# A change to a kernel

A Trainium2 kernel in raw Bass. Each change is traced through the code before it is run; then its result is given, and at the end why.

## The inputs

The reference program's inputs, by name, type and shape:

~~~text
L0_attn_x: float32 [2, 1024, 256]
L0_attn_W_K: float32 [16, 128, 256]
L0_attn_W_Q: float32 [16, 128, 256]
L0_attn_W_V: float32 [16, 128, 256]
L0_attn_W_O: float32 [256, 2048]
L0_ffn_router_weight: float32 [32, 256]
L0_ffn_e_score_correction_bias: float32 [32]
L0_ffn_gate_proj: float32 [32, 128, 256]
L0_ffn_up_proj: float32 [32, 128, 256]
L0_ffn_down_proj: float32 [32, 256, 128]
L0_ffn_shared_gate: float32 [256, 256]
L0_ffn_shared_up: float32 [256, 256]
L0_ffn_shared_down: float32 [256, 256]
~~~

## The kernel

This version passes the check below. Parts that the changes do not touch are left out, as marked.

~~~python
import concourse.bass as bass
import numpy as np
from concourse import mybir
from contextlib import ExitStack
F32 = mybir.dt.float32
F32R = mybir.dt.float32r
BF16 = mybir.dt.bfloat16
ALU = mybir.AluOpType
ACT = mybir.ActivationFunctionType
AX = mybir.AxisListType
P = 128
B, S, D = 2, 1024, 256
H, DH = 16, 128
E, I, SI = 32, 128, 256
G, TOPG, TOPK = 8, 4, 8
# ... lines 16 to 19 left out
ND = D // P
NT = S // P
NQ = 512
NC = S // NQ
BC = NQ // P
PAIRS = H // 2
EX = E + SI // I
# ... lines 27 to 36 left out
MIDDLE = """
# ... lines 38 to 56 left out
def items(order):
    return [(w[0], *(int(i) for i in w[1:].split(".")), *([0] * ("." not in w))) for w in order.split()]
PROJ = [(1, "q", 0), (1, "k", 0), (1, "q", 1), (1, "k", 1),
        (0, "q", 0), (0, "k", 0), (0, "q", 1), (0, "k", 1)] + [(None, "v", n) for n in range(NT // 2)]
NX = len(PROJ)
X_OWN = 4
ROWS = 2 * NT
TRS = 2 * (BC + NT)
BANKED = TRS + 2 * 2 * NC
NP = B * PAIRS
STATS, APPLY = 2 * BC + 1, BC + 4
TILES = 96
PT = TILES // 2
# ... lines 70 to 78 stand in the diff
TASKS = [("s", 0, NT), ("m", 0, PT), ("m", 1, PT), ("s", 1, NT)]
TAIL = 36
COMBINE = NT + PT + 6
YQ, XQ, GATHERS = 4, 4, 64
SCATTER_FROM, GATHER_FROM = 15, 15 + NT * TOPK // 2
def task(g):
    for what, b, n in TASKS:
        if g < n:
            return what, b, g
# ... lines 88 to 93 left out
def after_attention():
# ... lines 95 to 99 left out
    for n in range(TAIL):
        step = step_items(n)
        for at in (1, 3) if n < 12 else (2,):
            if extra:
                step.insert(at, extra.pop(0))
# ... lines 105 to 122 left out
START, PAIR, MIDDLE = items(START), items(PAIR), items(MIDDLE)
# ... lines 124 to 129 left out
def walk(order):
    count = {"TW": 0, "V": 0, "XYLMQJZ": 0}
    for kind, k, n in order:
# ... lines 133 to 141 left out
    return sum(kind in "XYLMQJZ" for kind, _, _ in order)
# ... lines 143 to 153 left out
def each_pair(engine, pair, unroll_from=NP, loop_to=NP):
    for first, end, order, x_before in RUNS:
        b = first // PAIRS
        if end - first == 1 or first >= unroll_from:
            for p in range(first, end):
                pair(b, p, order, (p - first) * NX + x_before)
        else:
            with engine.Fori(first, min(end, loop_to) if first < loop_to else end) as p:
                pair(b, p, order, (p - first) * NX + x_before)
            for p in range(loop_to, end) if first < loop_to else ():
                pair(b, p, order, (p - first) * NX + x_before)
def pow_count(q):
    return sum(5 if n in NEWTON else 1 for n in range(q))
def apply_count(q):
    return sum(BC if n in NEWTON else APPLY for n in range(q))
# ... lines 169 to 176 left out
def layer(nc, x, w_a, w_b, w_o, router, bias, experts, out):
    with ExitStack() as ctx:
        build(nc, ctx, x, w_a, w_b, w_o, router, bias, experts, out)
def build(nc, ctx, x, w_a, w_b, w_o, router, bias, experts, out):
    def sb(name, shape, dt=F32, until=ctx):
# ... lines 182 to 188 stand in the diff
    xT_lo = sb("xT_lo", [P, ND, B * S], F32R)
    ident, ident_bf = sb("ident", [P, P]), sb("ident_bf", [P, P], BF16)
    causal = sb("causal", [P, P], BF16)
    zero, neg_half = sb("zero", [P, 1]), sb("neg_half", [P, 1])
    xn = sb("xn", [P, NT, D])
# ... lines 194 to 196 left out
    raw_a, a_hi, a_lo = sb("raw_a", [P, 1024]), sb("a_hi", [P, 1024], F32R), sb("a_lo", [P, 1024], F32R)
# ... lines 198 to 200 left out
    rw, bias_bc = sb("router_w", [P, ND, E]), sb("bias_bc", [P, E])
    rw_hi, rw_lo = sb("router_hi", [P, ND, E], F32R), sb("router_lo", [P, ND, E], F32R)
# ... lines 203 to 222 left out
    expT_b1, counts_b1 = raw_a[0:E, :], raw_b[:, 0:(NT + 1) * E]
    with ExitStack() as attention:
        prob = [sb(f"prob{c}", [P, BC, NQ * (c + 1)], F32, attention) for c in range(NC)]
        pT_hi = [sb(f"pT_hi{n}", [P, NQ], F32R, attention) for n in range(3)]
        pT_lo = [sb(f"pT_lo{n}", [P, NQ], F32R, attention) for n in range(3)]
        split_to = [sb(f"split_to{n}", [P, 2 * GU + 2 * D], F32R, attention) for n in range(2)]
        raw = [sb(f"raw{n}", [P, GU + D], F32, attention) for n in range(2)]
# ... lines 230 to 237 left out
        raw_o = sb("raw_o", [P, 2, D], F32, attention)
        o_hi = [sb(f"o_hi{a}", [P, D], F32R, attention) for a in range(2)]
        o_lo = [sb(f"o_lo{a}", [P, D], F32R, attention) for a in range(2)]
        pL_hi, pL_lo = [sb(w, [P, 2 * P], F32R, attention) for w in ("pL_hi", "pL_lo")]
        z_hi, z_lo = [sb(w, [P, NQ], F32R, attention) for w in ("z_hi", "z_lo")]
    with ExitStack() as routing:
        sb("below_split", [P, 6 * S + 6 * NQ], F32, routing)
        room_b0 = [sb(f"room{n}", [P, S], F32, routing) for n in range(3)]
# ... lines 246 to 264 stand in the diff
    rooms = [[r[:, :] for r in room_b0], [r[:, :] for r in room_b1]]
    rank_parts = [[rooms[b][1][:, n * NQ:(n + 1) * NQ].rearrange("p (t g h) -> p t g h", g=G, h=G)
                   for n in range(2)] for b in range(B)]
    expT, counts = [expT_b0[:, :], expT_b1], [counts_b0[:, :], counts_b1]
# ... lines 269 to 273 left out
    ps_s = [ctx.enter_context(nc.psum_tensor(f"ps_s{n}", [P, S], F32)) for n in range(2)]
    ps_t = [ctx.enter_context(nc.psum_tensor(f"ps_t{n}", [P, NQ], F32)) for n in range(2)]
    ps_z = ctx.enter_context(nc.psum_tensor("ps_z", [P, NQ], F32))
    ps_x = ctx.enter_context(nc.psum_tensor("ps_x", [P, NQ], F32))
    ps_gu = [ps_s[n][:, 0:NQ] for n in range(2)]
    ps_xT = [ps_s[n][:, NQ:] for n in range(2)]
    ps_hT = ps_t[0][:, 0:D]
    ps_y = [ps_t[1][:, :], ps_z[:, :]]
    s_const, s_load = sem("const"), [sem(f"load{n}") for n in range(B * NT // 2)]
    s_in, s_router = sem("in"), sem("router")
    s_raw_a, s_raw_b = sem("raw_a"), sem("raw_b")
    s_raw_o = [sem(f"raw_o{a}") for a in range(2)]
    s_stats, s_pow, s_apply = sem("stats"), sem("pow"), sem("apply")
    s_a, s_b, s_v1 = sem("split_a"), sem("split_b"), sem("split_v1")
    s_o = [sem(f"split_o{a}") for a in range(2)]
    s_pool = sem("pool_hi")
    s_scores, s_max, s_exp = sem("scores"), sem("max"), sem("exp")
    s_bank, s_hi, s_bank_free = sem("bank"), sem("pT_hi"), sem("bank_free")
    s_pv = sem("pv")
    s_x, s_x_hi, s_x_free = sem("x"), sem("x_hi"), sem("x_free")
    s_z_hi, s_z_lo = sem("z_hi"), sem("z_lo")
    s_inv = sem("inv_sum")
    s_route, s_seen, s_slots, s_tables = sem("route"), sem("seen"), sem("slots"), sem("tables")
# ... lines 297 to 304 stand in the diff
    s_ys = [sem(f"ys{n}") for n in range(YQ)]
    s_yg, s_acc = [sem(f"yg{n}") for n in range(GATHERS)], sem("acc")
    s_need = sem("need")
    s_out = [sem(f"out{b}") for b in range(B)]
    EXP0, BANK0, PV0, X0, O0 = 2, 2, 3, 1, 1
    WS0, YS0 = 16, 16
# ... lines 311 to 317 left out
    X_TOKENS = X0 + X_LAST + count_of(LAST, ("Y", 2 * NC - 1, ND - 1)) + 1
    def y_done(b, t):
        return 2 * NT + b * TILES + t
    block = ctx.enter_context(nc.Block())
    @block.sync
    def _(sp):
        for n in range(B * NT // 2):
            b, t = divmod(2 * n, NT)
            sp.dma_start(acc[:, 2 * n:2 * n + 2, :],
                         x[b, t * P:(t + 2) * P, :].rearrange("(t p) d -> p t d", p=P))\
                .then_inc(s_load[n], 16)
# ... lines 329 to 412 stand in the diff
            sp.wait_ge(s_acc, b * NT * TOPK + done)
            sp.dma_start(out[b, t * P:(t + 2) * P, :].rearrange("(t p) d -> p t d", p=P),
                         acc[:, 2 * n:2 * n + 2, :]).then_inc(s_out[b], 16)
        for b in range(B):
            sp.wait_ge(s_out[b], 16 * NT // 2)
        for n in range(YQ):
            sp.wait_ge(s_ys[n], YS0 + 16 * B * PT // 2 // YQ)
    @block.gpsimd
    def _(pool):
# ... lines 422 to 427 left out
        for m in (ident, ident_bf):
            pool.affine_select(out=m[:, :], in_=m[:, :], compare_op=ALU.not_equal, fill=1.0,
                               base=0, pattern=[[-1, P]], channel_multiplier=1).then_inc(s_const, 1)
        pool.affine_select(out=causal[:, :], in_=causal[:, :], compare_op=ALU.is_ge, fill=MASKED,
# ... lines 432 to 435 left out
        def split(hi, lo, src, count, done):
            pool.tensor_tensor(hi, src, zero[:, 0:1].to_broadcast([P, src.shape[-1]]),
                               ALU.add).then_inc(s_pool, 1)
            pool.wait_ge(s_pool, count + 1)
            pool.tensor_tensor(lo, src, hi.bitcast(F32), ALU.subtract).then_inc(done, 1)
        def power(q):
            pool.wait_ge(s_stats, (q + 1) * STATS)
            k, own = q % 2, pow_count(q)
# ... lines 444 to 448 left out
            pool.wait_ge(s_pow, own + 1)
            pool.tensor_tensor(tmp[:, k, :], inv[:, k, :], inv[:, k, :], ALU.mult).then_inc(s_pow, 1)
            pool.wait_ge(s_pow, own + 2)
            pool.tensor_tensor(tmp2[:, k, :], tmp[:, k, :], var[:, k, :], ALU.mult).then_inc(s_pow, 1)
            pool.wait_ge(s_pow, own + 3)
            pool.tensor_scalar(tmp[:, k, :], tmp2[:, k, :], -0.5, 1.5, ALU.mult, ALU.add).then_inc(s_pow, 1)
            pool.wait_ge(s_pow, own + 4)
            pool.tensor_tensor(scale[:, k, :], inv[:, k, :], tmp[:, k, :], ALU.mult).then_inc(s_pow, 1)
        def split_a(count):
            for part in range(2):
                at = slice(part * 512, (part + 1) * 512)
# ... lines 460 to 489 left out
        pool.affine_select(out=tri[:, :], in_=tri[:, :], compare_op=ALU.is_gt, fill=0.0,
                           base=0, pattern=[[1, P]], channel_multiplier=-1).then_inc(s_const, 1)
        pool.affine_select(out=below[:, :, :], in_=below[:, :, :], compare_op=ALU.is_gt, fill=0.0,
                           base=0, pattern=[[1, E], [-1, E]], channel_multiplier=0).then_inc(s_const, 1)
        pool.affine_select(out=earlier[:, :, :], in_=earlier[:, :, :], compare_op=ALU.is_gt, fill=0.0,
                           base=0, pattern=[[1, G], [-1, G]], channel_multiplier=0).then_inc(s_const, 1)
        def split_v1(p, count, x_before):
            pool.wait_ge(s_x_free, x_before + X0)
            pool.wait_ge(s_pv, PV0 + p * TRS)
            split(flat(v_hi[1]), flat(v_lo[1]), flat(v_raw), count, s_v1)
        def split_o1(p, count):
# ... lines 501 to 510 stand in the diff
                xs[b], bass.IndirectOffsetOnAxis(ap=slots[b][:, t, k:k + 1], axis=0),
                xn[:, t, :], None).then_inc(s_xs[b], 16)
        def paced_scatters(p, values, done):
            for n, v in enumerate(values):
                pool.wait_ge(s_pv, PV0 + p * TRS + v)
                scatter(0, (p - PAIRS - 3) * 16 + done + n)
# ... lines 517 to 524 stand in the diff
                split_a(n)
                n += 2
                if order is MIDDLE:
                    power(2)
                    power(3)
                elif order is ROUTE:
# ... lines 531 to 543 stand in the diff
            dispatching = not early and p >= PAIRS + 3
            if dispatching:
                if p == PAIRS + 3:
                    pool.wait_ge(s_slots, 1)
                    pool.wait_ge(s_zeroed, 16 * B * PAIRS)
# ... lines 549 to 551 left out
            split(b_hi[:, :], b_lo[:, :], raw_b[:, :], n, s_b)
            if dispatching:
                paced_scatters(p, range(5, 13), 3)
            pool.wait_ge(s_raw_o[0], 16 * p + 32)
            pool.wait_ge(s_pv, PV0 + p * TRS + t_count(2, 0) + 1)
            split(o_hi[0][:, :], o_lo[0][:, :], raw_o[:, 0, :], n + 1, s_o[0])
# ... lines 558 to 566 stand in the diff
        def behind_task(g):
            pool.wait_ge(s_y, 2 * g + 2)
        def gather(b, i):
            t, k = gathered(i)
            n = (b * NT * TOPK + i) % GATHERS
            pool.indirect_dma_start(
                yg[n], None, xs[b],
                bass.IndirectOffsetOnAxis(ap=slots[b][:, t, k:k + 1], axis=0)).then_inc(s_yg[n], 16)
# ... lines 575 to 594 left out
    def _(pe):
        pe.sem_inc(s_pv, PV0)
        pe.wait_ge(s_const, 8)
        def three(to, w_hi, w_lo, m_hi, m_lo, start, stop, joins=False):
            pe.matmul(to, w_hi, m_hi, start=start, stop=False, skip_group_check=joins)
            pe.matmul(to, w_hi, m_lo, start=False, stop=False, skip_group_check=joins)
            return pe.matmul(to, w_lo, m_hi, start=False, stop=stop, skip_group_check=joins)
        def transpose_xn(q, d, bank):
            for t in range(BC):
                pe.wait_ge(s_apply, apply_count(q + 1) - BC + t + 1)
                last = pe.transpose(bank[:, t * P:(t + 1) * P],
                                    xn[:, q % NC * BC + t, d * P:(d + 1) * P], ident[:, :])
            last.then_inc(s_x, 1)
        def project(b, n, bank, weights):
            a, what, part = PROJ[n]
            if a == 1:
                pe.wait_ge(s_b, weights)
                w_hi, w_lo = b_hi, b_lo
            else:
                pe.wait_ge(s_a, weights)
                w_hi, w_lo = a_hi, a_lo
            if what == "v":
                for j in range(2):
                    t = b * S + (2 * part + j) * P
                    for d in range(ND):
                        m = slice(512 + d * 2 * DH, 512 + (d + 1) * 2 * DH)
                        last = three(bank[:, j * 2 * DH:(j + 1) * 2 * DH],
                                     xT_hi[:, d, t:t + P], xT_lo[:, d, t:t + P],
                                     w_hi[:, m], w_lo[:, m], d == 0, d == ND - 1)
            else:
                at = 0 if what == "q" else ND * DH
                t = b * S + part * NQ
                for d in range(ND):
                    w = slice(at + d * DH, at + (d + 1) * DH)
                    last = three(bank[:, :], w_hi[:, w], w_lo[:, w], xT_hi[:, d, t:t + NQ],
                                 xT_lo[:, d, t:t + NQ], d == 0, d == ND - 1)
            last.then_inc(s_x, 1)
        def scores(a, r, row, x_need):
# ... lines 633 to 635 left out
            to = ps_s[r % 2]
            pe.matmul(to[:, r * P:(r + 1) * P], ident_bf[:, :], causal[:, :], start=True, stop=False,
                      skip_group_check=True)
            for k0 in range(0, width(r), NQ):
                k1 = max(min(width(r), k0 + NQ), k0 + 2 * P)
                diagonal = k0 <= r * P < k1
                last = three(to[:, k0:k1], q_hi[a][:, q], q_lo[a][:, q], k_hi[a][:, k0:k1],
                             k_lo[a][:, k0:k1], not diagonal, True, diagonal)
            last.then_inc(s_scores, 1)
        def transpose(c, n, bank, use, rows):
            pe.wait_ge(s_bank_free, use + BANK0 - 1)
            pe.wait_ge(s_exp, rows + EXP0)
            for j in range(max(n - c * BC, 0), BC):
                last = pe.transpose(bank[:, j * P:(j + 1) * P], prob[c][:, j, n * P:(n + 1) * P],
                                    ident[:, :])
            last.then_inc(s_bank, 1)
        def times_v(a, c, n, t, t_use):
# ... lines 653 to 659 left out
            three(ps_z[:, q0:], v_hi[a][:, n, :], v_lo[a][:, n, :], m_hi, m_lo, n == 0,
                  n == (c + 1) * BC - 1).then_inc(s_pv, 1)
        def project_out(a, n, bank, use, chunk, weights):
            pe.wait_ge(s_bank_free, use + BANK0 - 1)
            pe.wait_ge(s_z_lo, chunk)
            pe.wait_ge(s_o[a], weights)
            for j in range(2):
                q = slice((2 * n + j) * P, (2 * n + j + 1) * P)
                last = three(bank[:, j * D:(j + 1) * D], z_hi[:, q], z_lo[:, q],
                             o_hi[a][:, :], o_lo[a][:, :], True, True)
            last.then_inc(s_bank, 1)
# ... lines 671 to 687 left out
        def logits(b, c, to):
            at = slice(b * S + c * NQ, b * S + (c + 1) * NQ)
            for d in range(ND):
                last = three(to[0:E, :], rw_hi[:, d, :], rw_lo[:, d, :], xT_hi[:, d, at],
                             xT_lo[:, d, at], d == 0, d == ND - 1)
            last.then_inc(s_x, 1)
        def transpose_scores(to, b):
            for t in range(NT):
                last = pe.transpose(to[:, t * E:(t + 1) * E], expT[b][:, t * P:(t + 1) * P],
                                    ident[0:E, 0:E])
            last.then_inc(s_x, 1)
        def count_ranks(b):
            pe.wait_ge(s_seen, b + 1)
            pe.matmul(ps_x[:, 0:NT * E], ones[:, :], seen[:, 0:NT, :].rearrange("p t e -> p (t e)"),
                      start=True, stop=False)
            pe.matmul(ps_x[:, 0:NT * E], tri[:, :], flat(chosen), start=False, stop=True)
            pe.matmul(ps_x[:, NT * E:(NT + 1) * E], ones[:, :], seen[:, NT, :],
# ... lines 705 to 711 stand in the diff
                word = pe.value_load(owners[b][0:1, w:w + 1], min_val=0, max_val=2 ** (WORD + 4) - 1)
                at_tile["word"], at_tile["expert"] = word, pe.snap(word & (E - 1))
            else:
                at_tile["expert"] = pe.snap(at_tile["expert"] + (at_tile["growth"] & 1), min_val=0,
                                            max_val=E - 1)
            at_tile["growth"] = at_tile["word"] >> (5 + n)
            return at_tile["expert"]
        def gate_up(g):
            what, b, i = task(g)
# ... lines 721 to 751 stand in the diff
            u = g - NT
            if u % 2 == 0:
                pe.wait_ge(s_xq[u // 2 % XQ], 16 * (u // 2 // XQ) + 16)
            for j in range(2):
                for d in range(ND):
                    at = (j * ND + d) * P
                    last = pe.transpose(ps_xT[u % 2][:, at:at + P],
                                        xq[u // 2 % XQ][:, u % 2 * 2 + j, d * P:(d + 1) * P], ident[:, :])
            last.then_inc(s_xT, 1)
        def transpose_h(g):
            if g == 0:
                pe.wait_ge(s_bank_free, BANK0 + NP * BANKED)
# ... lines 764 to 766 left out
            for j in range(2):
                last = pe.transpose(ps_hT[:, j * I:(j + 1) * I], h[g % 2][:, j * I:(j + 1) * I], ident[:, :])
            last.then_inc(s_hT, 1)
        def down(g):
            what, _, _ = task(g)
            if g == NTASK - 1:
                pe.wait_ge(s_hT_out, g + 1)
            if g == 0:
                pe.wait_ge(s_bank_free, BANK0 + NP * BANKED)
            elif g == 1:
                pe.wait_ge(s_z_lo, NP * 4)
# ... lines 778 to 781 left out
            for j in range(2):
                at = slice(j * I, (j + 1) * I)
                to = ps_y[g % 2][:, 0:D] if what == "s" else ps_y[g % 2][:, j * D:(j + 1) * D]
                last = pe.matmul(to, hT[g % 2][:, at], downs[g][j],
                                 start=what == "m" or j == 0, stop=what == "m" or j == 1)
                if what == "m":
# ... lines 788 to 794 stand in the diff
            elif kind == "B":
                transpose_h(g)
            elif kind == "C":
                down(g)
            elif kind == "E":
                transpose_rows(g)
        for kind, k, n, m in walk(START):
# ... lines 802 to 806 left out
            elif kind == "X":
                half = 1 if PROJ[k][1] != "v" and PROJ[k][2] == 1 or k >= X_OWN + 6 else 0
                pe.wait_ge(s_x_free, X0 + count_of(START, ("Y", half, ND - 1)) + 1)
# ... lines 810 to 814 left out
        def pair(b, p, order, x_before):
            then = 1 if order is MIDDLE else b
            for kind, k, n, m in walk(order):
                if kind in "XYLMQJZ":
                    pe.wait_ge(s_x_free, x_before + m + X0)
                if kind == "X":
                    own = k < X_OWN
                    project(b if own else then, k, ps_x,
                            p + 1 if own else 2 * (p + 1) + (1 if k < X_OWN + 4 else 2))
                elif kind == "Y":
                    transpose_xn(norm_of(order, k), n, ps_x)
                elif kind == "L":
                    logits(k, n, ps_x)
                elif kind == "M":
                    transpose_scores(ps_x, k)
                elif kind == "Q":
                    count_ranks(k)
                elif kind == "J":
                    pe.wait_ge(s_slots, k + 1)
                    turn(ps_x[0:NT * TOPK, 0:P], best[:, :, :].rearrange("p t k -> p (t k)"), P)
                elif kind == "Z":
                    turn(ps_x[0:1, 0:NT * TOPK], worst[k], NT * TOPK)
                elif kind in "ABCE":
                    moe(kind, k)
                else:
                    attend(kind, k, n, m, p, order, x_before)
        each_pair(pe, pair)
        for kind, g, _ in tail_items():
            moe(kind, g)
    @block.scalar
    def _(act):
        act.dma_start(raw_a[:, :], w_a[0]).then_inc(s_raw_a, 16)
# ... lines 847 to 849 left out
        def xn_high(half, d, bank, use):
            act.wait_ge(s_x, use + 1)
            act.activation(xT_hi[:, d, half * NQ:(half + 1) * NQ], bank[:, :],
                           ACT.Copy).then_inc(s_x_hi, 1)
        def project(n, bank, use):
            a, what, part = PROJ[n]
            act.wait_ge(s_x, use + 1)
            if what == "v":
# ... lines 858 to 860 left out
                act.activation(v_hi[0][:, t, :], src[:, 0], ACT.Copy).then_inc(s_x_hi, 1)
# ... lines 862 to 864 left out
            else:
                act.activation(k_hi[a][:, part * NQ:(part + 1) * NQ], bank[:, :],
                               ACT.Copy).then_inc(s_x_hi, 1)
# ... lines 868 to 873 left out
        def attend(kind, k, n, m, p):
# ... lines 875 to 879 left out
            elif kind == "T":
                t = t_count(k, n)
                act.wait_ge(s_bank, p * BANKED + m + 1)
                act.wait_ge(s_pv, p * TRS + t + PV0 - 2)
                j = max(n - c * BC, 0)
                to = pL_hi[:, P:] if j == BC - 1 else pT_hi[t % 3][:, j * P:]
                act.activation(to, ps_t[m % 2][:, j * P:], ACT.Copy).then_inc(s_hi, 1)
            elif kind == "V" and n == (c + 1) * BC - 1:
                act.wait_ge(s_pv, p * TRS + m + PV0 + 1)
                act.activation(z_hi[:, :], ps_z[:, :], ACT.Copy).then_inc(s_z_hi, 1)
        def load_rows(q):
# ... lines 891 to 893 left out
            act.dma_start(xq[q % XQ], xs[b][i * NQ:(i + 1) * NQ, :].rearrange("(t p) d -> p t d", p=P))\
                .then_inc(s_xq[q % XQ], 16)
        def rows_due(u):
            q = u // 2 + XQ
            if u % 2 == 0 or q >= B * PT // 2 or PT // 2 <= q < PT // 2 + XQ - 2:
                return []
            return range(PT // 2, q + 1) if q == PT // 2 + XQ - 2 else [q]
        def store_rows(q):
            b, i = divmod(q, PT // 2)
            act.wait_ge(s_y_out, 2 * q + 2)
            act.dma_start(xs[b][i * NQ:(i + 1) * NQ, :].rearrange("(t p) d -> p t d", p=P),
                          yq[q % YQ].rearrange("p (t d) -> p t d", d=D)).then_inc(s_ys[q % YQ], 16)
        def moe(kind, g):
            what, b, i = task(g)
            u = g - NT
            if kind == "A":
                act.wait_ge(s_gu, g + 1)
# ... lines 911 to 913 left out
                if g == 0:
                    for q in range(XQ):
                        load_rows(q)
            elif kind == "B":
                act.wait_ge(s_hT, g + 1)
                if g >= 2:
                    act.wait_ge(s_y, 2 * g - 2)
                act.activation(hT[g % 2], ps_hT, ACT.Copy).then_inc(s_hT_out, 1)
                if 3 <= u <= B * PT + 1 and u % 2:
                    store_rows(u // 2 - 1)
            elif kind == "C" and what == "m":
                act.wait_ge(s_y, 2 * g + 2)
                q = u // 2
                if q >= YQ and u % 2 == 0:
                    act.wait_ge(s_ys[q % YQ], YS0 + 16 * (q // YQ))
# ... lines 929 to 937 stand in the diff
            bank = [ps_x, ps_z][(m or 0) % 2]
            if kind == "Y":
                xn_high(k, n, bank, m)
# ... lines 941 to 944 left out
        def pair(_, p, order, x_before):
            for kind, k, n, m in walk(order):
                if kind == "X":
                    project(k, ps_x, x_before + m)
                elif kind == "Y":
                    xn_high(k, n, ps_x, x_before + m)
                elif kind == "L":
                    act.wait_ge(s_x, x_before + m + 1)
                    act.activation(expT[k][:, n * NQ:(n + 1) * NQ], ps_x[0:E, :], ACT.Exp,
                                   scale=-1.0).then_inc(s_x_hi, 1)
                elif kind == "M":
                    act.wait_ge(s_x, x_before + m + 1)
                    act.activation(flat(score), ps_x[:, 0:NT * E], ACT.Copy).then_inc(s_x_hi, 1)
                elif kind == "Q":
                    act.wait_ge(s_x, x_before + m + 1)
                    act.activation(counts[k], ps_x[:, 0:(NT + 1) * E], ACT.Copy).then_inc(s_x_hi, 1)
                elif kind == "J":
                    act.wait_ge(s_x, x_before + m + 1)
                    act.activation(worst_by[k], ps_x[0:NT * TOPK, 0:P], ACT.Copy).then_inc(s_x_hi, 1)
                elif kind == "Z":
                    act.wait_ge(s_x, x_before + m + 1)
                    act.activation(worst_row[k], ps_x[0:1, 0:NT * TOPK], ACT.Copy).then_inc(s_x_hi, 1)
                elif kind in "ABCE":
                    moe(kind, k)
                elif kind in "RTVW":
                    attend(kind, k, n, m, p)
        each_pair(act, pair)
        for kind, g, _ in tail_items():
# ... lines 973 to 975 left out
    def _(dve):
        dve.sem_inc(s_bank_free, BANK0)
        dve.sem_inc(s_x_free, X0)
        def norm(q, stage):
# ... lines 980 to 982 left out
            if stage < 2:
                own = q * STATS
                for t in range(2 * stage, 2 * stage + 2):
                    dve.bn_stats(stats[:, k, t, :], acc[:, tile + t, :]).then_inc(s_stats, 1)
                if stage == 1:
                    dve.wait_ge(s_stats, own + BC)
                    for t in range(BC):
                        dve.bn_aggr(mv[:, k, t, :], stats[:, k, t, :]).then_inc(s_stats, 1)
                    dve.wait_ge(s_stats, own + 2 * BC)
# ... lines 992 to 994 left out
            if stage == 2:
                own = apply_count(q)
                dve.wait_ge(s_pow, pow_count(q + 1))
                if q not in NEWTON:
                    dve.tensor_tensor(tmp[:, k, :], inv[:, k, :], inv[:, k, :],
                                      ALU.mult).then_inc(s_apply, 1)
                    dve.wait_ge(s_apply, own + 1)
                    dve.tensor_tensor(tmp2[:, k, :], tmp[:, k, :], var[:, k, :],
                                      ALU.mult).then_inc(s_apply, 1)
                    dve.wait_ge(s_apply, own + 2)
                    dve.tensor_scalar(tmp[:, k, :], tmp2[:, k, :], -0.5, 1.5, ALU.mult, ALU.add)\
                        .then_inc(s_apply, 1)
                    dve.wait_ge(s_apply, own + 3)
                    dve.tensor_tensor(scale[:, k, :], inv[:, k, :], tmp[:, k, :],
                                      ALU.mult).then_inc(s_apply, 1)
                    dve.wait_ge(s_apply, own + 4)
            for t in range(2 * stage - 4, 2 * stage - 2):
                dve.tensor_scalar(xn[:, q % NC * BC + t, :], acc[:, tile + t, :], mv[:, k, t, 0:1],
                                  scale[:, k, t:t + 1], ALU.subtract, ALU.mult).then_inc(s_apply, 1)
        def xn_low(half, d, bank, use):
            at = slice(half * NQ, (half + 1) * NQ)
            dve.wait_ge(s_x_hi, use + 1)
            dve.tensor_tensor(xT_lo[:, d, at], bank[:, :], xT_hi[:, d, at].bitcast(F32),
                              ALU.subtract).then_inc(s_x_free, 1)
        def project(n, bank, use):
            a, what, part = PROJ[n]
            dve.wait_ge(s_x_hi, use + 1)
            if what == "v":
                src = bank[:, :].rearrange("p (t a h) -> p a t h", t=2, a=2)
                t = slice(2 * part, 2 * part + 2)
                dve.tensor_tensor(v_lo[0][:, t, :], src[:, 0], v_hi[0][:, t, :].bitcast(F32),
                                  ALU.subtract).then_inc(s_x_free, 1)
            elif what == "q":
                at = slice(part * NQ, (part + 1) * NQ)
                dve.scalar_tensor_tensor(q_lo[a][:, at], bank[:, :], DH ** -0.5,
                                         q_hi[a][:, at].bitcast(F32), ALU.mult,
                                         ALU.subtract).then_inc(s_x_free, 1)
            else:
                at = slice(part * NQ, (part + 1) * NQ)
                dve.tensor_tensor(k_lo[a][:, at], bank[:, :], k_hi[a][:, at].bitcast(F32),
                                  ALU.subtract).then_inc(s_x_free, 1)
# ... lines 1036 to 1039 left out
        def attend(kind, k, n, m, b, p):
# ... lines 1041 to 1045 left out
            elif kind == "T":
                t = t_count(k, n)
                j = max(n - c * BC, 0)
                hi = pL_hi[:, P:] if j == BC - 1 else pT_hi[t % 3][:, j * P:]
                lo = pL_lo[:, P:] if j == BC - 1 else pT_lo[t % 3][:, j * P:]
                dve.wait_ge(s_hi, p * TRS + t + 1)
                dve.tensor_tensor(lo, ps_t[m % 2][:, j * P:], hi.bitcast(F32),
                                  ALU.subtract).then_inc(s_bank_free, 1)
                if n == 0:
                    dve.reciprocal(inv_sum[:, c, :], row_sum[:, c, :]).then_inc(s_inv, 1)
            elif kind == "V" and n == (c + 1) * BC - 1:
                dve.wait_ge(s_z_hi, p * 4 + k + 1)
                dve.tensor_tensor(z_lo[:, :], ps_z[:, :], z_hi[:, :].bitcast(F32),
                                  ALU.subtract).then_inc(s_z_lo, 1)
            elif kind == "W":
                dve.wait_ge(s_bank, p * BANKED + m + 1)
                dve.wait_ge(s_inv, p * 4 + k + 1)
                for j in range(2):
                    q = 2 * n + j
                    to = acc[:, b * NT + c * BC + q, :]
                    last = dve.scalar_tensor_tensor(
                        to, ps_t[m % 2][:, j * D:(j + 1) * D], inv_sum[:, c, q:q + 1],
                        to, ALU.mult, ALU.add)
                last.then_inc(s_bank_free, 1)
# ... lines 1070 to 1078 left out
        def route(b, stage):
# ... lines 1080 to 1093 left out
            elif stage == 2:
                step(dve.tensor_tensor(group[:, :, :], group[:, :, :], pair_a[:, :, :], ALU.max))
                ready()
                step(dve.tensor_tensor(group[:, :, :], group[:, :, :], pair_b[:, :, :], ALU.max))
# ... lines 1098 to 1104 stand in the diff
                this = group[:, :, :].unsqueeze(3).to_broadcast([P, NT, G, G])
                step(dve.tensor_tensor(above, other, this, ALU.is_gt),
                     dve.tensor_tensor(level, other, this, ALU.is_equal))
            elif stage == 4:
# ... lines 1109 to 1143 left out
        def dispatch(b, stage):
# ... lines 1145 to 1180 left out
            elif stage < 13:
# ... lines 1182 to 1184 left out
                same, part = [r.rearrange("p (t k e) -> p t k e", k=TOPK, e=E) for r in room[0:2]]
# ... lines 1186 to 1193 left out
            else:
# ... lines 1195 to 1202 left out
                if stage == 18:
# ... lines 1204 to 1212 left out
                    dve.tensor_tensor(owners[b][:, :], bits[:, :],
                                      owner[:, :].rearrange("p (w i) -> p w i", i=WORD)[:, :, 0],
                                      ALU.add).then_inc(s_tables, 1)
        written = {}
        def last_write(b, t, signal, count):
            if (b, t) in written:
                dve.wait_ge(*written[b, t])
            written[b, t] = signal, count
        def moe(kind, g):
            what, b, i = task(g)
# ... lines 1223 to 1231 left out
            elif kind == "C" and what == "s":
                if g == 0:
                    dve.wait_ge(s_bank_free, BANK0 + NP * BANKED)
                dve.wait_ge(s_y, 2 * g + 2)
                last_write(b, i, s_y_add, b * NT + i + 1)
# ... lines 1237 to 1245 stand in the diff
            dve.wait_ge(s_yg[at % GATHERS], 16 * (at // GATHERS) + 16)
            last_write(b, t, s_acc, at + 1)
            to = acc[:, b * NT + t, :]
            dve.scalar_tensor_tensor(to, yg[at % GATHERS], ck[b][:, t, k:k + 1], to,
                                     ALU.mult, ALU.add).then_inc(s_acc, 1)
        for kind, k, n, m in walk(START):
# ... lines 1252 to 1262 left out
        def pair(b, p, order, x_before):
            for kind, k, n, m in walk(order):
                if kind == "N":
                    if n == 0 and order is LAST and k >= NC:
                        use = count_of(order, ("W", k, 1)) + 1
                        dve.wait_ge(s_bank_free, BANK0 + p * BANKED + use)
                    if n == 2 and order is LAST and k == NC:
                        dve.wait_ge(s_xs[0], 16 * NT * TOPK)
                    norm(norm_of(order, k), n)
                elif kind == "X":
                    project(k, ps_x, x_before + m)
                elif kind == "Y":
                    xn_low(k, n, ps_x, x_before + m)
                elif kind == "L":
                    dve.wait_ge(s_x_hi, x_before + m + 1)
                    part = expT[k][:, n * NQ:(n + 1) * NQ]
                    dve.tensor_scalar(part, part, 1.0, None, ALU.add).then_inc(s_x_free, 1)
                elif kind == "M":
                    dve.wait_ge(s_x_hi, x_before + m + 1)
                    dve.reciprocal(flat(score), flat(score)).then_inc(s_x_free, 1)
                elif kind == "G":
                    route(k, n)
                elif kind == "K":
                    dispatch(k, n)
                elif kind == "Q":
                    dve.wait_ge(s_x_hi, x_before + m + 1)
                    dve.tensor_tensor(rooms[k][0][:, 0:E * NT].rearrange("p (e j) -> p e j", j=NT),
                                      counts[k][:, NT * E:].unsqueeze(2).to_broadcast([P, E, NT]),
                                      thr[:, :].unsqueeze(1).to_broadcast([P, E, NT]),
                                      ALU.is_gt).then_inc(s_x_free, 1)
                elif kind == "J":
                    dve.wait_ge(s_x_hi, x_before + m + 1)
                    dve.tensor_reduce(worst[k], worst_by[k], AX.X, ALU.min).then_inc(s_x_free, 1)
                elif kind == "Z":
                    dve.wait_ge(s_x_hi, x_before + m + 1)
                    step(dve.tensor_reduce(worst_of[k], worst_row[k].rearrange("p (t k) -> p k t", k=TOPK),
                                           AX.X, ALU.min))
                    ready()
                    dve.tensor_scalar(need[k][:, :], worst_of[k], -1.0, BIG,
                                      ALU.mult, ALU.add).then_inc(s_x_free, 1)
                elif kind in "ABCE":
                    moe(kind, k)
                else:
                    attend(kind, k, n, m, b, p)
        each_pair(dve, pair)
        for kind, k, n in tail_items():
# ... lines 1309 to 1312 left out
def kernel(**inputs):
# ... lines 1314 to 1322 left out
    second = [w[1::2].reshape(PAIRS, P, ND * DH) for w in (wq, wk)]
    v2 = wv.reshape(PAIRS, 2, P, ND, DH).transpose(0, 2, 3, 1, 4).reshape(PAIRS, P, ND * 2 * DH)
    wo = a["L0_attn_W_O"].reshape(D, H, DH).transpose(1, 2, 0)
    def shared(w):
# ... lines 1327 to 1349 left out
~~~

## The check

Each version is built for the chip and then run in the instruction-level simulator with its race detector on. The run must end, and the outputs must be finite and agree with the reference within bounds. A version can fail by a data race, a semaphore race, a deadlock, NaN or inf, wrong values, a read of memory that it has not written, or a refusal by the build. The simulator fills memory that was never written with NaN and refuses most reads of bytes that still belong to an earlier tile.

## Change 1, to the kernel above

~~~diff
--- before.py
+++ after.py
@@ -70,9 +70,9 @@
 WORD = 16
 BIG = 16384.0
 GU = 2 * ND * I
-RING, WC = 8, 2 * GU
-PRE, WITH_PRE = 6, 5
-PRE_LAST = EX - PRE * WITH_PRE
+RING, WC = 8, GU + D
+NSH = SI // I
+WITH_PRE = 5
 NEWTON = range(NC, B * NC + 2)
 NS = B * NT
 NTASK = NS + B * PT
@@ -182,7 +182,7 @@
         return until.enter_context(nc.sbuf_tensor(name, shape, dt))
     def sem(name):
         return ctx.enter_context(nc.semaphore("s_" + name))
-    ws = nc.dram_tensor("ws", [EX, P, 2 * GU], F32, kind="Internal").ap()
+    ws = nc.dram_tensor("ws", [NSH, P, 2 * GU], F32, kind="Internal").ap()
     xs = [nc.dram_tensor(f"xs_{b}", [TILES * P, D], F32, kind="Internal").ap() for b in range(B)]
     acc = sb("acc", [P, B * NT, D])
     xT_hi = sb("xT_hi", [P, ND, B * S], F32R)
@@ -246,19 +246,19 @@
         counts_b0 = sb("counts", [P, (NT + 1) * E], F32, routing)
         expT_b0 = sb("expT", [E, S], F32, routing)
     below_ring = sb("below_ring", [P, 12 * D])
-    ring_cols = sb("ring", [P, RING * WC], F32R)
-    down_cols = sb("ring_down", [P, RING * D])
-    ring_down = [down_cols[:, n * D:(n + 1) * D] for n in range(RING)]
+    ring_cols = sb("ring", [P, RING * WC])
     ring = [ring_cols[:, n * WC:(n + 1) * WC] for n in range(RING)]
-    later = sb("later", [P, 6 * D])
+    shared_gu = [sb(f"shared_gu{n}", [P, 2 * GU], F32R)[:, :] for n in range(NSH)]
+    shared_down = [sb(f"shared_down{n}", [P, D])[:, :] for n in range(NSH)]
+    later = sb("later", [P, 12 * D])
     with ExitStack() as routing:
         room_b1 = [sb(f"late_room{n}", [P, S], F32, routing) for n in range(3)]
-    yg = [sb(f"yg{n}", [P, D])[:, :] for n in range(24)]
+    yg = [sb(f"yg{n}", [P, D])[:, :] for n in range(20)]
     yg += [t[:, d, n * D:(n + 1) * D].bitcast(F32) for t in (xT_hi, xT_lo) for d in range(ND) for n in range(S // D)]
-    yg += [t[:, n * D:(n + 1) * D] for t, count in ((later, 6), (below_ring, 12), (raw_a, 4)) for n in range(count)]
+    yg += [t[:, n * D:(n + 1) * D] for t, count in ((later, 12), (below_ring, 12), (raw_a, 4)) for n in range(count)]
     yg += [xn[:, t, :] for t in range(NT)]
     xq = [sb(f"xq{n}", [P, 4, D])[:, :, :] for n in range(XQ)]
-    xs_hi, xs_lo = [[t[:, n * NQ:(n + 1) * NQ] for n in range(2)] for t in (a_hi, a_lo)]
+    xsT = [sb(f"xsT{n}", [P, NQ])[:, :] for n in range(2)]
     sg, h = [[sb(f"{w}{n}", [P, 2 * I])[:, :] for n in range(2)] for w in ("sg", "h")]
     hT = [sb(f"hT{n}", [P, 2 * I])[:, :] for n in range(2)]
     yq = [sb(f"yq{n}", [P, 4 * D])[:, :] for n in range(YQ)]
@@ -297,8 +297,8 @@
     s_zeroed, s_xs = sem("zeroed"), [sem(f"xs{b}") for b in range(B)]
     s_raw, s_pre = [sem(f"raw{n}") for n in range(2)], sem("pre_split")
     s_ws = [sem(f"ws{n}") for n in range(2)]
-    s_ring, s_w = [sem(f"ring{n}") for n in range(RING)], sem("weights")
-    s_xq, s_xT, s_xs_hi, s_xs_lo = [sem(f"xq{n}") for n in range(XQ)], sem("xT"), sem("xs_hi"), sem("xs_lo")
+    s_ring, s_w, s_shared = [sem(f"ring{n}") for n in range(RING)], sem("weights"), sem("shared")
+    s_xq, s_xT, s_xsT = [sem(f"xq{n}") for n in range(XQ)], sem("xT"), sem("xsT")
     s_gu, s_silu, s_h = sem("gu"), sem("silu"), sem("h")
     s_hT, s_hT_out = sem("hT"), sem("hT_out")
     s_y, s_y_out, s_y_add = sem("y"), sem("y_out"), sem("y_add")
@@ -329,84 +329,72 @@
         sp.dma_start(rw[:, :, :], router).then_inc(s_in, 16)
         sp.dma_start(bias_bc[:, :], bias.partition_broadcast(P)).then_inc(s_in, 16)
         for n in range(2):
-            sp.dma_start(raw[n][:, 0:GU], experts[n][:, 0:GU]).then_inc(s_raw[n], 16)
+            sp.dma_start(raw[n][:, 0:GU], experts[E + n][:, 0:GU]).then_inc(s_raw[n], 16)
             sp.sem_inc(s_ws[n], WS0)
         sp.wait_ge(s_const, CONSTS)
-        def store_split(e, p, k, last):
-            sp.wait_ge(s_pre, p * PRE + k + 1)
-            sp.dma_start(ws[e], split_to[k % 2][:, 0:2 * GU].bitcast(F32)).then_inc(s_ws[k % 2], 16)
-            if not last:
-                sp.dma_start(raw[k % 2][:, 0:GU], experts[e + 2][:, 0:GU]).then_inc(s_raw[k % 2], 16)
-        def pair(p, now, then, count, fill):
+        def store_split(k):
+            sp.wait_ge(s_pre, k + 1)
+            sp.dma_start(ws[k], split_to[k][:, 0:2 * GU].bitcast(F32)).then_inc(s_ws[k], 16)
+        def pair(p, now, then, storing, fill):
             sp.wait_ge(s_a, 2 * (p + 1))
             if then is not None:
                 sp.dma_start(raw_a[:, :], w_a[then]).then_inc(s_raw_a, 16)
-            if count:
-                store_split(p * PRE, p, 0, False)
+            if storing:
+                store_split(0)
             sp.wait_ge(s_o[1], p + O0)
             sp.dma_start(raw_o[:, 1, :], w_o[now * 2 + 1]).then_inc(s_raw_o[1], 16)
-            for k in range(1, min(count, 3)):
-                store_split(p * PRE + k, p, k, count < PRE and k >= count - 2)
+            if storing:
+                store_split(1)
             sp.wait_ge(s_b, p + 1)
             if then is not None:
                 sp.dma_start(raw_b[:, :], w_b[then]).then_inc(s_raw_b, 16)
             sp.wait_ge(s_o[0], p + 1)
             if then is not None:
                 sp.dma_start(raw_o[:, 0, :], w_o[then * 2]).then_inc(s_raw_o[0], 16)
-            for k in range(3, count):
-                store_split(p * PRE + k, p, k, count < PRE and k >= count - 2)
             if fill:
                 for rows in xs:
                     to = rows.rearrange("(i t p) d -> i p t d", i=PAIRS, p=P)[now]
                     sp.dma_start(to, flat(taken).unsqueeze(1).to_broadcast([P, TILES // PAIRS, D]))\
                         .then_inc(s_zeroed, 16)
         with sp.Fori(0, WITH_PRE) as i:
-            pair(i, i, i + 1, PRE, True)
+            pair(i, i, i + 1, False, True)
         for p in range(WITH_PRE, PAIRS):
-            pair(p, p, (p + 1) % PAIRS, PRE_LAST * (p == WITH_PRE), True)
+            pair(p, p, (p + 1) % PAIRS, p == WITH_PRE, True)
         with sp.Fori(0, PAIRS - 1) as i:
-            pair(PAIRS + i, i, i + 1, 0, False)
-        pair(NP - 1, PAIRS - 1, None, 0, False)
-        def relay(idx):
-            sp.wait_ge(s_ring[(idx - 2) % RING], 32 * (idx // RING) + 32)
+            pair(PAIRS + i, i, i + 1, False, False)
+        pair(NP - 1, PAIRS - 1, None, False, False)
+        def relay(e):
+            sp.wait_ge(s_ring[e % RING], 16 * (e // RING) + 16)
             sp.sem_inc(s_w, 1)
         def again(place):
-            slot = (-1 - place) % RING
-            loads = sum((idx - 2) % RING == slot for idx in range(2 + E))
-            sp.wait_ge(s_ring[slot], 32 * (loads + place // RING))
+            sp.wait_ge(s_ring[(-1 - place) % RING], 16 * (E // RING + place // RING))
             sp.sem_inc(s_w, 1)
-        def load(slot, which):
-            sp.dma_start(ring[slot].bitcast(F32), ws[which]).then_inc(s_ring[slot], 16)
-            sp.dma_start(ring_down[slot], experts[which][:, GU:]).then_inc(s_ring[slot], 16)
+        def load(e):
+            sp.dma_start(ring[e % RING], experts[e]).then_inc(s_ring[e % RING], 16)
         def until_done(b, e):
             until = sp.value_load(ends[b][0:1, e:e + 1], min_val=0, max_val=TILES)
             sp.wait_ge(s_y, until + y_done(b, 0))
-        for idx in range(2 + E):
-            if idx == 0:
-                sp.wait_ge(s_tables, 1)
-            elif idx == 2:
-                relay(1)
-                sp.wait_ge(s_pv, PV0 + NP * TRS)
-            elif RING <= idx < RING + 2:
-                sp.wait_ge(s_y, y_done(0, 0))
-            elif idx >= RING + 2:
-                until_done(0, idx - 2 - RING)
-            load((idx - 2) % RING, E + idx if idx < 2 else idx - 2)
-            if idx not in (0, 2):
-                relay(idx - 1)
-        relay(2 + E - 1)
+        sp.wait_ge(s_tables, 1)
+        for n in range(NSH):
+            sp.wait_ge(s_ws[n], WS0 + 16)
+            sp.dma_start(shared_gu[n].bitcast(F32), ws[n]).then_inc(s_shared, 16)
+            sp.dma_start(shared_down[n], experts[E + n][:, GU:]).then_inc(s_shared, 16)
+        sp.wait_ge(s_pv, PV0 + NP * TRS)
+        for e in range(E):
+            if e >= RING:
+                until_done(0, e - RING)
+            load(e)
+            if e > 0:
+                relay(e - 1)
+        relay(E - 1)
         for place in range(RING, E):
             if place == RING:
                 sp.wait_ge(s_tables, 2)
             until_done(1, E - 1 - (place - RING))
-            load((-1 - place) % RING, E - 1 - place)
+            load(E - 1 - place)
             if place > RING:
                 again(place - 1)
-        for n in range(2):
-            until_done(1, E - 1 - (E + n - RING))
-            load((-1 - E - n) % RING, E + n)
-            again(E + n - 1)
-        again(E + 1)
+        again(E - 1)
         for n in range(B * NT // 2):
             b, t = divmod(2 * n, NT)
             done = NT * TOPK - NT + t + 2
@@ -501,10 +489,9 @@
             pool.wait_ge(s_raw_o[1], 16 * p + 16)
             pool.wait_ge(s_bank, p * BANKED + 1)
             split(o_hi[1][:, :], o_lo[1][:, :], raw_o[:, 1, :], count, s_o[1])
-        def pre_split(p, k, count):
-            pool.wait_ge(s_raw[k % 2], 16 * (PRE // 2 * p + k // 2) + 16)
-            pool.wait_ge(s_ws[k % 2], 16 * (PRE // 2 * p + k // 2) + WS0)
-            split(split_to[k % 2][:, 0:GU], split_to[k % 2][:, GU:2 * GU], raw[k % 2][:, 0:GU], count, s_pre)
+        def pre_split(k, count):
+            pool.wait_ge(s_raw[k], 16)
+            split(split_to[k][:, 0:GU], split_to[k][:, GU:2 * GU], raw[k][:, 0:GU], count, s_pre)
         def scatter(b, i):
             t, k = divmod(i, TOPK)
             pool.indirect_dma_start(
@@ -517,8 +504,8 @@
         def pair(b, p, order, x_before):
             early = b == 0
             looped = not isinstance(p, int)
-            own = PRE if looped and early else PRE_LAST * (not looped and p == WITH_PRE)
-            n = (6 + PRE) * p + 5 if own else 6 * p + 5 + EX
+            own = not looped and p == WITH_PRE
+            n = 6 * p + 5 + (0 if looped or own else NSH)
             if order is not LAST:
                 pool.wait_ge(s_raw_a, 16 * p + 32)
                 pool.wait_ge(s_x, x_before)
@@ -531,13 +518,13 @@
                     power(4)
                     power(5)
                 if own:
-                    pre_split(p, 0, n)
+                    pre_split(0, n)
                     n += 1
             split_v1(p, n, x_before)
             split_o1(p, n + 1)
             n += 2
-            for k in range(1, min(own, 3)):
-                pre_split(p, k, n)
+            if own:
+                pre_split(1, n)
                 n += 1
             if order is LAST:
                 return
@@ -558,9 +545,6 @@
             n += 2
             if dispatching:
                 paced_scatters(p, range(14, 19), 11)
-            for k in range(3, own):
-                pre_split(p, k, n)
-                n += 1
         each_pair(pool, pair, PAIRS + 3, WITH_PRE)
         power(6)
         power(7)
@@ -705,7 +689,7 @@
                       start=True, stop=True).then_inc(s_x, 1)
         def turn(to, t, rows):
             pe.transpose(to, t, ident[0:rows, 0:rows]).then_inc(s_x, 1)
-        weights, downs, at_tile = {}, {}, {}
+        downs, at_tile = {}, {}
         def expert(b, j):
             w, n = divmod(j, WORD)
             if n == 0:
@@ -721,31 +705,35 @@
             if g < 2:
                 pe.wait_ge(s_exp, NP * ROWS + EXP0 - 1 + g)
             if what == "s":
-                if i == 0:
-                    pe.wait_ge(s_w, 2 if b == 0 else 2 + E + E - RING + 2)
+                if i == 0 and b == 0:
+                    pe.wait_ge(s_shared, 32 * NSH)
                 if i == 0 and b == 1:
                     pe.wait_ge(s_x_free, X_TOKENS)
-                weights[g] = ring[RING - 2:] if b == 0 else [ring[RING - 1], ring[RING - 2]]
-                downs[g] = ring_down[RING - 2:] if b == 0 else [ring_down[RING - 1], ring_down[RING - 2]]
+                downs[g] = shared_down
                 at = slice(b * S + i * P, b * S + (i + 1) * P)
-                rows = [[(xT_hi[:, d, at], xT_lo[:, d, at]) for d in range(ND)]] * 2
             else:
                 if i == 0:
                     pe.wait_ge(s_tables, b + 1)
                 first, second = expert(b, 2 * i), expert(b, 2 * i + 1)
                 at = [e & (RING - 1) if b == 0 else (e & (RING - 1)) * -1 + (RING - 1) for e in (first, second)]
-                weights[g] = [ring_cols[:, bass.ds(a * WC, WC)] for a in at]
-                downs[g] = [down_cols[:, bass.ds(a * D, D)] for a in at]
-                pe.wait_ge(s_w, second + (3 if b == 0 else 3 + E - RING))
-                pe.wait_ge(s_xs_lo, g - NT + 1)
-                cuts = [[slice((j * ND + d) * P, (j * ND + d + 1) * P) for d in range(ND)] for j in range(2)]
-                rows = [[(xs_hi[g % 2][:, c], xs_lo[g % 2][:, c]) for c in cut] for cut in cuts]
+                w = [ring_cols[:, bass.ds(a * WC, WC)] for a in at]
+                downs[g] = [part[:, GU:] for part in w]
+                pe.wait_ge(s_w, second + (1 if b == 0 else 1 + E - RING))
+                pe.wait_ge(s_xsT, g - NT + 1)
             for j in range(2):
-                hi, lo = [weights[g][j][:, at:at + GU].rearrange("p (m d i) -> p d m i", m=2, d=ND)
-                          for at in (0, GU)]
                 to = ps_gu[g % 2][:, j * 2 * I:(j + 1) * 2 * I].rearrange("p (m i) -> p m i", m=2)
-                for d in range(ND):
-                    last = three(to, *rows[j][d], hi[:, d], lo[:, d], d == 0, d == ND - 1)
+                if what == "s":
+                    hi, lo = [shared_gu[j][:, part:part + GU].rearrange("p (m d i) -> p d m i", m=2, d=ND)
+                              for part in (0, GU)]
+                    for d in range(ND):
+                        last = three(to, xT_hi[:, d, at], xT_lo[:, d, at], hi[:, d], lo[:, d],
+                                     d == 0, d == ND - 1)
+                else:
+                    both = w[j][:, 0:GU].rearrange("p (m d i) -> p d m i", m=2, d=ND)
+                    for d in range(ND):
+                        c = (j * ND + d) * P
+                        last = pe.matmul(to, xsT[g % 2][:, c:c + P], both[:, d], start=d == 0,
+                                         stop=d == ND - 1)
             last.then_inc(s_gu, 1)
         def transpose_rows(g):
             _, b, i = task(g)
@@ -788,7 +776,7 @@
                     last.then_inc(s_y, 1)
             if what == "s":
                 last.then_inc(s_y, 2)
-            del weights[g], downs[g]
+            del downs[g]
         def moe(kind, g):
             if kind == "A":
                 gate_up(g)
@@ -929,9 +917,8 @@
                 act.activation(yq[q % YQ][:, u % 2 * NQ:(u % 2 + 1) * NQ], ps_y[g % 2],
                                ACT.Copy).then_inc(s_y_out, 1)
             elif kind == "E":
-                act.wait_ge(s_xT, u + 1)
-                act.wait_ge(s_gu, g - 1)
-                act.activation(xs_hi[g % 2], ps_xT[u % 2], ACT.Copy).then_inc(s_xs_hi, 1)
+                if rows_due(u):
+                    act.wait_ge(s_xT, u + 1)
                 for q in rows_due(u):
                     load_rows(q)
         for kind, k, n, m in walk(START):
@@ -1098,7 +1085,7 @@
             elif stage == 3:
                 if b == 0:
                     for n in range(2):
-                        dve.wait_ge(s_ws[n], 16 * (EX // 2) + WS0)
+                        dve.wait_ge(s_ws[n], 16 + WS0)
                     dve.wait_ge(s_zeroed, 16 * B * PAIRS)
                 above, level = rank_parts[b]
                 other = group[:, :, :].unsqueeze(2).to_broadcast([P, NT, G, G])
@@ -1237,9 +1224,9 @@
                 to = acc[:, b * NT + i, :]
                 dve.tensor_tensor(to, ps_y[g % 2][:, 0:D], to, ALU.add).then_inc(s_y_add, 1)
             elif kind == "E":
-                dve.wait_ge(s_xs_hi, u + 1)
-                dve.tensor_tensor(xs_lo[g % 2], ps_xT[u % 2], xs_hi[g % 2].bitcast(F32),
-                                  ALU.subtract).then_inc(s_xs_lo, 1)
+                dve.wait_ge(s_xT, u + 1)
+                dve.wait_ge(s_gu, g - 1)
+                dve.tensor_copy(xsT[g % 2], ps_xT[u % 2]).then_inc(s_xsT, 1)
         def combine(b, i):
             t, k = gathered(i)
             at = b * NT * TOPK + i
~~~

### Trace

1. Hunks in order.
- Constants: `WC = GU + D` = 768, `NSH` = 2, `PRE` and `PRE_LAST` gone.
- `ws`: shrinks to 2 entries.
- SBUF: the ring is F32 with the down part inside. New are `shared_gu`, `shared_down` and `xsT`. `later` has 12 blocks and `yg` 20 of its own.
- Semaphores: `s_shared` and `s_xsT` arrive; `s_xs_hi` and `s_xs_lo` go.
- SP: splits are stored once, in pair 5; new shared loads, and one DMA per expert.
- Pool: two splits, new `n`.
- PE: routed experts use one fp32 matmul per `d`, shared ones keep `three`.
- ACT: "E" only loads rows.
- DVE: `s_ws` bound is 16 + WS0, and "E" is a `tensor_copy`.

2. Space. GU = 512. From the base of the released attention area, the old sizes were 12288 + 32768 + 8192 + 6144 = 59392 bytes. The new ones are 12288 + 24576 + 8192 + 2048 + 12288 = 59392. `late_room` therefore stays where it was. After it, `yg` gives back 4096 and `xsT` takes 4096, so `sg` and everything later keep their addresses. The total is unchanged.

3. Do early loads hit live attention data? `prob` takes 24576 bytes and the six `pT` 12288, ending at 36864. `split_to` covers 36864..49152 and `raw` 49152..55296. The ring now covers 12288..36864, inside `prob`/`pT`. Every `load(e)` follows `sp.wait_ge(s_pv, PV0 + NP * TRS)`, the last PV product. `shared_gu` at 36864..45056 sits exactly on old slots 6 and 7, which were also loaded after `s_tables` 1. `shared_down` at 45056..47104 is on `split_to` and, in routing, on the third `room_b0`. Its load also follows `sp.wait_ge(s_tables, 1)`, whose increment ends `dispatch(0)` at stage 18. Whether a view of that room is read later lies in omitted lines; the printed ones show none.

4. Splits and `ws`. `raw[n]` is loaded with experts 32 and 33, +16 each. At p = 5 Pool waits for 16, writes `split_to[0]`, and `s_pre` reaches 1; SP then stores `ws[0]`. Split 1 follows `split_o1`, and SP's `store_split(1)` follows the `raw_o[1]` load, which waits for `s_o[1]`. The order agrees on both sides, with no circle. `s_ws[n]` reaches 16 + 16 = 32. DVE waits for 32 before it writes rooms, and SP waits for 32 before it reads `ws[n]`. Store-to-load through DRAM is ordered by the full count.

5. `s_pool` counts. Each pair but the last makes these six splits: two of a, then v1, o1, b, o0. Looped pairs 0..4 use 6p + 5. At p = 5, n = 35 and the eight splits are numbered in issue order. At p = 6 the base must be 35 + 8 = 43, and 6*6 + 5 + 2 = 43. Would a looped pair of batch 1 miss the +2? The expression `0 if looped or own` would undercount there, and `lo` could start before `hi` is complete. From p = 11 Pool is unrolled by `first >= unroll_from`. For 8..10 the omitted `RUNS` decides. In those pairs Python evaluates `p >= PAIRS + 3` and tests it in `if dispatching:`, which suits integers only, so a register p is not indicated. No shown line makes the fault real.

6. `s_w`, batch 0. `relay(0)` comes after `load(1)` and gives 1; expert e gives e + 1; expert 31 gives 32. PE waits for `second + 1`. `relay(e)` waits for 16*(e//8) + 16 on slot e%8: e = 8 needs 32, the second load. Reload 8 first waits for `until_done(0, 0)`, which is s_y at 16 + ends[0], so the down matmuls are finished. Gate matmuls precede them on PE, which runs matmuls in order.

7. `s_w`, batch 1. Places 0..7 need 25..32, all met by 32. Place 8 is expert 23 in slot 7; `again(8)` waits for 16*(4 + 1) = 80, the fifth load of slot 7, and gives 33 = 8 + 25. Place 31 is expert 0 in slot 0, waits for 16*7 = 112, and gives 56 = 31 + 25. PE's slot (31 & 7)*-1 + 7 = 0 matches. Padding tiles that stay on place 31 read slot 0, which nothing overwrites afterwards.

8. Shared weights. Four DMAs bring `s_shared` to 64 = `32 * NSH`, and PE waits for 64 at b = 0, i = 0. Batch 1's shared tasks come later on the same queue. Neither `yg` nor the ring overlaps those buffers, so dropping the second wait costs nothing.

9. Operands. `ring_cols[:, bass.ds(a * WC, WC)]` ends at most at 7*768 + 768 = 6144, the buffer's width. `part[:, GU:]` is 256 columns, what `downs` needs. The routed matmul has F32 `xsT` [128,128] and F32 `both[:, d]` [128,2,128], giving 256 output columns within one bank. The `d` = 0 matmul has `start`. The j = 1 start clears the bank's bits only after j = 0 has finished, so its data remain. Shared operands are F32R on both sides, as `three` had before. fp32 products of unsplit values are no coarser than the hi/lo form.

10. `xsT`. DVE waits for `s_xT` at u + 1 and `s_gu` at g - 1. For g = 10 that is 9, so `gate_up(8)` has read `xsT[0]`. PE waits for `s_xsT` at g - NT + 1. The `ps_xT[u % 2]` bank is refilled with no printed wait in `transpose_rows`; `gate_up(g-2)` ahead of it on PE has waited for `s_xsT` at u - 1, which covers the evacuation if E(g) follows A(g-2). The `s_gu` wait needs that same order. No circle appears.

11. ACT "E". `rows_due(1)` is [4]; it writes `xq[0]` after `s_xT` at 2, so both transposes of that slot are finished. For u = 0 the list is empty and nothing is touched. `hT`, `yq` and `ys` keep their own waits. `store_rows(q)` still follows `s_y_out`, which follows PE's wait for the row load.

12. `yg`. Slots 0..19 are own, 20..35 `xT` batch 0, 36..47 `later`, 48..59 `below_ring`, 60..63 `raw_a`. The first 64 stop before `xn`. Gathers of batch 0 need its finished rows, long after its shared tasks. `xT` of batch 1 is not used.

13. `xq` moved down 4096 bytes, to 79872..96256. Its first loads follow ACT's A at g = 0, hence `s_gu` 1, hence all exponentials through the `s_exp` wait. Which attention buffer lies in the added 4096 bytes, and what `load_rows` waits for, is omitted. Old `xq` already lay in that neighbourhood, but this does not close the question; nothing printed shows a conflict.

14. Weighing. Counts, slots, sizes and operand types agree throughout, and no certain fault was found. The riskiest new access is the `shared_down` load over the third `room_b0`, closed as far as printed by `sp.wait_ge(s_tables, 1)`. Behind it come the moved `xq` and the Pool count, where a miss would show as a data race. The forecast is a pass.

Verdict before the run: it passes the check (chance of passing: 79 in 100).

### Result

The version passed the check. It also gave the right result on a Trainium2 chip.

## Why change 1 passed

A near version deadlocked:

~~~text
DeadlockException: Deadlock detected!
simulate(): machine quiescent with 15 timeline(s) still parked — deadlock:
  The program has branches, so an instruction said to be still to come may never run.
  Core 0: DVE is stuck at I-18379 (EventSemaphore, just before kernel.py:1093): s_ws0 (Sem147) is 32 and must be >= 288. Everything found on this core that adds to it has run; SP I-115 (DMACopy, kernel.py:337) is the last in program order.
[cut]
~~~

From that version to this one:

~~~diff
--- before.py
+++ after.py
@@ -1086,5 +1086,5 @@
                 if b == 0:
                     for n in range(2):
-                        dve.wait_ge(s_ws[n], 16 * (EX // 2) + WS0)
+                        dve.wait_ge(s_ws[n], 16 + WS0)
                     dve.wait_ge(s_zeroed, 16 * B * PAIRS)
                 above, level = rank_parts[b]
~~~

The place that could most easily have broken is `s_ws`. The change cuts its stores from 17 per semaphore (`EX // 2` with `EX` = 34) to one, so every wait on it must shrink as well. SP now adds `WS0` = 16 once and 16 for the single `store_split(k)`, which makes 32 at most. The line that keeps DVE right is `dve.wait_ge(s_ws[n], 16 + WS0)`: it needs exactly 32, so it is met, and only after the store has read `split_to[n]` in full.

The near version differs in that line alone. It kept `16 * (EX // 2) + WS0` = 16 * 17 + 16 = 288. The message says that `s_ws0` "is 32 and must be >= 288" and that every increment found has run, an SP DMACopy being the last. DVE then never reaches the rank comparisons of stage 3, and 14 other timelines stay parked, likely on what DVE should signal.

The deciding rule comes from the code and the message: a wait must not exceed what its remaining increments can add. That full increments mean landed data is the Trainium skill's statement (DMA: Bandwidth & Descriptors), and it is why 32 suffices for reusing `split_to` and for reading `ws[n]`.

The trace in hindsight. Step 4 decided it: it recounted `s_ws[n]` as 16 + 16 = 32 and matched that to both the DVE and the SP wait, the very place where the near version stops. One reason in step 13 is false. At g = 0 PE waits for `s_exp` at `NP * ROWS + EXP0 - 1`, one less than at g = 1, so `s_gu` 1 does not show through that wait that all exponentials are finished. The forecast did not depend on it. The SBUF sums (59392 on both sides), the `s_w` values 33 and 56, the ring waits 80 and 112, and the 64 `yg` slots all recount correctly.

Steps 3, 5 and 13 rested on left-out lines. Step 5 guessed from `p >= PAIRS + 3` that pairs 8 to 10 are not looped. The passing run reports no race from the `shared_down` load, the Pool count or the moved `xq`, which settles those doubts for the checker; the chip run shows a right result only.

To carry over. When a change removes repeated DMA stores that count on a semaphore, recount every wait on that semaphore on all engines, including one in a distant stage that only guards reuse of the memory, against the start value plus the increments that remain.
